# A change to a kernel

A Trainium2 kernel in raw Bass. Each change is traced through the code before it is run; then its result is given, and at the end why.

## The inputs

From the reference program:

~~~python
kernel_name = 'mk_seq_preln_d2_jaxref_r4_9a7f6c'
~~~

The reference program's inputs, by name, type and shape:

~~~text
L0_attn_hidden_states: float32 [2, 2048, 256]
L0_attn_Wq: float32 [256, 256]
L0_attn_bq: float32 [256]
L0_attn_Wk: float32 [256, 256]
L0_attn_bk: float32 [256]
L0_attn_Wv: float32 [256, 256]
L0_attn_bv: float32 [256]
L0_attn_Wo: float32 [256, 256]
L0_attn_bo: float32 [256]
L0_attn_rel_bias: float32 [32, 16]
L0_ffn_gate_w: float32 [8, 256]
L0_ffn_lb_bias: float32 [8]
L0_ffn_w1: float32 [8, 256, 256]
L0_ffn_w2: float32 [8, 256, 256]
L0_ffn_cfc: float32 [256, 256]
L0_ffn_cproj: float32 [256, 256]
L1_attn_Wq: float32 [256, 256]
L1_attn_Wk: float32 [64, 256]
L1_attn_Wv: float32 [64, 256]
L1_attn_Wo: float32 [256, 256]
L1_attn_q_gain: float32 [16]
L1_attn_pair_mix: float32 [8, 2, 2]
L1_ffn_w_gate: float32 [704, 256]
L1_ffn_w_up: float32 [704, 256]
L1_ffn_w_down: float32 [256, 704]
~~~

## The kernel

This version passes the check below. Parts that the changes do not touch are left out, as marked.

~~~python
from contextlib import ExitStack
import numpy as np
import concourse.bass as bass
from concourse import mybir
ALU = mybir.AluOpType
ACT = mybir.ActivationFunctionType
AX = mybir.AxisListType
F32 = mybir.dt.float32
BF16 = mybir.dt.bfloat16
I32 = mybir.dt.int32
U32 = mybir.dt.uint32
P = 128
# ... lines 13 to 15 left out
TPC = CH // P
# ... lines 17 to 30 left out
START = 1
# ... lines 32 to 44 left out
        self.eng, self.sem, self.per, self.base, self.n = eng, sem, per, done * per, 0
# ... lines 46 to 55 left out
class Norm:
# ... lines 57 to 77 left out
    def normalise(self, dve, c, st, x, s_xhat_free, n_free):
# ... lines 79 to 82 left out
        for t in range(TPC):
            dve.tensor_scalar(self.xhat[:, t], x[:, t], self.mv[:, t, 0:1], self.rstd[:, t:t + 1],
                              ALU.subtract, ALU.mult).then_inc(self.s_xhat, 1)
# ... lines 86 to 95 left out
def phase_qkv(nc, k, X_d, Wq, bq, Wk, bk, Wv, bv, rel_bias):
    with ExitStack() as ctx:
# ... lines 98 to 100 left out
        sem = lambda name: new_semaphore(nc, ctx, sems, name)
# ... lines 102 to 174 left out
        def _(pool):
# ... lines 176 to 178 left out
            for b in range(B):
                for cls in range(2):
                    pool.dma_start(k.LS[b * NH:(b + 1) * NH, cls],
                                   line[:, cls * D:(cls + 1) * D].unsqueeze(1).to_broadcast([NH, P, D])).then_inc(s_lstored, 16)
                pool.dma_start(k.BC[b * NG:(b + 1) * NG].rearrange("g c j -> (g c j)").unsqueeze(0),
# ... lines 184 to 186 left out
        def _(dve):
            dve.wait_ge(s_w, START + 16 * NLOAD)
            dve.tensor_scalar(bqs[:, :], bqk[:, 0], HD ** -0.5, None, ALU.mult).then_inc(s_bqs, 1)
# ... lines 190 to 195 left out
            dve.tensor_scalar(far[:, :, :, :], far[:, :, :, :], BIAS_GAIN, None, ALU.mult).then_inc(s_far, 1)
# ... lines 197 to 292 left out
def phase_attention(nc, k, Wgu, Wd):
# ... lines 294 to 315 left out
    with ExitStack() as ctx:
# ... lines 317 to 319 left out
        sem = lambda name: new_semaphore(nc, ctx, sems, name)
# ... lines 321 to 432 left out
        def _(pool):
            for par in range(2):
                pool.memset(kk[KR:KR + NPART, par].rearrange("r j t -> r (j t)"), 1.0).then_inc(s_ones, 1)
            def body(par, pair, more, more2):
                g = pair * 2 + par
                pool.wait_ge(s_kv[par], START + (pair + 1) * 16 * (2 + HG))
                for n, (qc, kt, pi) in enumerate(tiles):
                    if n in banded:
# ... lines 441 to 443 left out
                        pool.tensor_tensor(tile, tile, ee[:, par, 2 * pi:2 * pi + 2, e:e + hi - lo], ALU.mult).then_inc(s_band, 1)
# ... lines 445 to 462 left out
        def _(dve):
# ... lines 464 to 468 left out
            def shifts(par, g):
# ... lines 470 to 475 left out
                for side in range(2):
                    st.mark(dve.tensor_tensor(sh[:, :, side].rearrange("p c (j q) -> p c j q", j=HG),
                                              far[:, side].unsqueeze(1).unsqueeze(3).to_broadcast([P, CPB, HG, TPC]), m, ALU.subtract))
# ... lines 479 to 596 left out
def phase_experts(nc, k, X_in, X_out, Wo, bo, gate, lb, w1, w2):
# ... lines 598 to 602 left out
    with ExitStack() as ctx:
# ... lines 604 to 606 left out
        sem = lambda name: new_semaphore(nc, ctx, sems, name)
# ... lines 608 to 684 left out
        def _(pool):
            def add_bias(par, pair):
                pool.wait_ge(s_ld[par], START + (pair + 1) * 32)
                pool.tensor_tensor(x_sb[:, par], x_sb[:, par], bo_sb[:, :].unsqueeze(1).to_broadcast([P, TPC, D]), ALU.add).then_inc(s_bias, 1)
            def body(par, pair, more):
                c = pair * 2 + par
                for e in range(NX):
                    for m in range(KH):
                        pool.wait_ge(s_relu, START + c * NH2 + KH * e + m + 1)
                        pool.wait_ge(s_out, START + c * NOUT + max(e - 1, 0) * TPC)
                        pool.tensor_tensor(hh[:, e % 2, m], rl[:, m], rl[:, m], ALU.mult).then_inc(s_sq, 1)
# ... lines 696 to 734 left out
        def _(dve):
# ... lines 736 to 738 left out
            def attention_out(n, st):
                for t in range(TPC):
# ... lines 741 to 744 left out
                    dve.tensor_tensor(att[:, t].rearrange("p (h e) -> p h e", e=HD), heads[:, :, 0:HD],
                                      rec[:, t].unsqueeze(2).to_broadcast([P, NH, HD]), ALU.mult).then_inc(s_att, 1)
# ... lines 747 to 758 left out
            def gates(par, n, st):
# ... lines 760 to 762 left out
                st.mark(dve.tensor_tensor(z[:, :, :], lg[:, :, :], lb_sb[:, :].unsqueeze(1).to_broadcast([P, TPC, NE]), ALU.add))
# ... lines 764 to 772 left out
                for i in range(TOPK):
                    st.mark(dve.tensor_tensor(oh[:, i], iota[:, :].unsqueeze(1).to_broadcast([P, TPC, NE]),
                                              idf[:, :, i:i + 1].to_broadcast([P, TPC, NE]), ALU.is_equal))
# ... lines 776 to 779 left out
                st.mark(dve.tensor_tensor(ws[:, :, :], sg[:, :, :], mask[:, :, :], ALU.mult))
# ... lines 781 to 787 left out
                dve.tensor_tensor(we[:, par], ws[:, :, :], tot[:, 2].unsqueeze(2).to_broadcast([P, TPC, NE]), ALU.mult).then_inc(s_we, 1)
                st.end()
            def accumulate(par, c, e):
                for t in range(TPC):
                    dve.wait_ge(s_out, START + c * NOUT + e * TPC + t + 1)
                    if e < NE:
                        ins = dve.scalar_tensor_tensor(out=x_sb[:, par, t], in0=ps_o[:, t % 2, 0:D], scalar=we[:, par, t, e:e + 1],
                                                       in1=x_sb[:, par, t], op0=ALU.mult, op1=ALU.add)
# ... lines 796 to 887 left out
                        if e == 1:
                            turn_sums(1 - par, pair + par, c + 1)
                        if e == 2:
                            turn_att(c + 1)
                        if e == 3:
                            project(c + 1)
                        if e == 5:
                            transpose_tiles(pe, c + 1, norm, ps_t, ident, s_at1, c + 2, s_tp)
                        if e == 6:
                            gate_scores(1 - par, c + 1)
            pe.wait_ge(s_w, START + 16 * 6)
            turn_sums(0, 0, 0)
            turn_att(0)
            project(0)
            transpose_tiles(pe, 0, norm, ps_t, ident, s_at1, 1, s_tp)
            gate_scores(0, 0)
            pe.wait_ge(s_wx, START + 32)
            pairs(pe, body)
def phase_local(nc, k, X_in, X_out, Wq, Wk, Wv, Wo, gain, mix):
    NQ, NKV = 16, 4
    REP = NQ // NKV
    NHD = NQ + NKV
    QKV = (NHD + NKV) * HD
    W = 64
    PAD = 32
    RMS_EPS = 1e-6
    SAFE = 60.0
    with ExitStack() as ctx:
        sb = lambda name, shape, dt=F32: ctx.enter_context(nc.sbuf_tensor(name, shape, dt))
        psum = lambda name, shape: ctx.enter_context(nc.psum_tensor(name, shape, F32))
        sems = []
        sem = lambda name: new_semaphore(nc, ctx, sems, name)
        ident = sb("d_ident", [P, P])
        w_sb = sb("d_w", [P, KD, QKV])
        wo = sb("d_wo", [P, KD, D])
        gain_sb = sb("d_gain", [P, NQ])
        g20 = sb("d_scale", [P, NHD])
        shf = sb("d_shift", [P, 3, NQ])
        mix_sb = sb("d_mix", [P, NQ // 2, 2, 2])
        maskd = sb("d_mask", [P, P])
        maskp = sb("d_mask_prev", [P, W])
        x_sb = sb("d_x", [P, 2, TPC, D])
        x_add = sb("d_x_add", [P, TPC, D])
        tab = sb("d_tab", [P, 2, TPC, 2 * HD])
        pm = sb("d_mask_first", [P, 2, W])
        norm = Norm(nc, ctx, sems, "d")
        xT = sb("d_xT", [P, KD, CH])
        qk = sb("d_qk", [P, TPC, NHD * HD])
        sq = sb("d_sq", [P, TPC, NHD * HD])
        ss = sb("d_ss", [P, 5, TPC, NHD])
        nrm = sb("d_nrm", [P, TPC, NHD * HD])
        t1 = sb("d_t1", [P, TPC, NHD * HD])
        t2 = sb("d_t2", [P, TPC, NHD * HD])
        qp = sb("d_qp", [P, TPC, REP, NKV, PAD])
        kp = sb("d_kp", [P, TPC, NKV, PAD])
        qT = sb("d_qT", [P, 2, TPC, REP * P])
        kz = sb("d_kz", [P, 2, NKV, TPC + 1, P])
        vn = sb("d_vn", [P, 2, TPC + 1, NKV, VW])
        pd = sb("d_pd", [P, 2, 2, 2, REP * P])
        pq = sb("d_pq", [P, 2, 2, 2, REP * W])
        yT = sb("d_yT", [P, REP * P])
        small = sb("d_small_pool", [1, 2])
        rec = sb("d_rec", [P, TPC, REP * NKV])
        yn = sb("d_yn", [P, TPC, D])
        ma = sb("d_mix_a", [P, TPC, D])
        mb = sb("d_mix_b", [P, TPC, D])
        zz = sb("d_z", [P, TPC, D])
        zT = sb("d_zT", [P, KD, CH])
        ps_a = psum("d_ps_a", [P, 2, CH])
        ps_b = psum("d_ps_b", [P, 2, CH])
        ps_d = psum("d_ps_d", [P, 2, CH])
        ps_p = psum("d_ps_p", [P, CH])
        ps_y = psum("d_ps_y", [P, CH])
        s_w, s_set, s_pre = sem("d_w_loaded"), sem("d_set"), sem("d_prepared")
        s_ld, s_st = [sem("d_ld0"), sem("d_ld1")], sem("d_stored")
        s_res = sem("d_x_add_loaded")
        s_dve, s_pool = sem("d_dve_steps"), sem("d_pool_steps")
        s_tp, s_xT0, s_xT1 = sem("d_transposed"), sem("d_xT0_ready"), sem("d_xT1_ready")
        s_proj, s_qkv, s_sq, s_ms, s_rt, s_rr = sem("d_projected"), sem("d_qkv_ready"), sem("d_squares"), sem("d_mean_square"), sem("d_root"), sem("d_scales_ready")
        s_nrm, s_rope, s_qt, s_qT, s_kt = sem("d_normed"), sem("d_rotated"), sem("d_q_turned"), sem("d_qT_ready"), sem("d_k_turned")
        s_kT0, s_kT1, s_slot = sem("d_kT0_ready"), sem("d_kT1_ready"), sem("d_previous_ready")
        s_d, s_p, s_ed, s_ep = sem("d_scores"), sem("d_scores_prev"), sem("d_exp"), sem("d_exp_prev")
        s_md, s_mp, s_pv, s_y = sem("d_masked"), sem("d_masked_prev"), sem("d_pv"), sem("d_y_copied")
        s_yt, s_yn, s_z, s_zt = sem("d_y_turned"), sem("d_y_normed"), sem("d_mixed"), sem("d_z_turned")
        s_zT0, s_zT1, s_o, s_add = sem("d_zT0_ready"), sem("d_zT1_ready"), sem("d_out_ready"), sem("d_added")
        start_semaphores(nc, sems)
        block = ctx.enter_context(nc.Block())
        NW = 9
        @block.sync
        def _(sp):
            def load(par, pair):
                c = pair * 2 + par
                sp.dma_start(x_sb[:, par], X_in[bass.ds(c * CH, CH), :].rearrange("(t p) d -> p t d", p=P)).then_inc(s_ld[par], 16)
            def load_tables(par, pair):
                c = pair * 2 + par
                sp.dma_start(tab[:, par].rearrange("p t n -> p (t n)"), k.rope_d[bass.ds(c % CPB, 1)].squeeze(0)).then_inc(s_ld[par], 16)
                sp.dma_start(pm[:, par], k.first_d[bass.ds(c % CPB, 1)].squeeze(0)).then_inc(s_ld[par], 16)
            def body(par, pair, more):
                c = pair * 2 + par
                if not isinstance(pair, int):
                    sp.wait_ge(norm.s_xhat, START + (c + 1) * TPC)
                    load(par, pair + 1)
                    sp.wait_ge(s_rope, START + c + 1)
                    sp.wait_ge(s_mp, START + c * 8 + 2)
                    load_tables(par, pair + 1)
                sp.wait_ge(s_st, START + c * 16)
                sp.dma_start(x_add[:, :, :], X_in[bass.ds(c * CH, CH), :].rearrange("(t p) d -> p t d", p=P)).then_inc(s_res, 16)
                sp.wait_ge(s_add, START + (c + 1) * TPC)
                sp.dma_start(X_out[bass.ds(c * CH, CH), :].rearrange("(t p) d -> p t d", p=P), x_add[:, :, :]).then_inc(s_st, 16)
            sp.dma_start(ident[:, :], k.ident_d).then_inc(s_w, 16)
            load(0, 0)
            load_tables(0, 0)
            load(1, 0)
            load_tables(1, 0)
            at = 0
            for w in (Wq, Wk, Wv):
                n = w.shape[1]
                sp.dma_start(w_sb[:, :, at:at + n], w.rearrange("(k p) m -> p k m", p=P)).then_inc(s_w, 16)
                at += n
            sp.dma_start(wo[:, :, :], Wo.rearrange("(k p) m -> p k m", p=P)).then_inc(s_w, 16)
            sp.dma_start(gain_sb[:, :], gain.partition_broadcast(P)).then_inc(s_w, 16)
            sp.dma_start(mix_sb[:, :, :, :].rearrange("p a b c -> p (a b c)"), mix.rearrange("a b c -> (a b c)").partition_broadcast(P)).then_inc(s_w, 16)
            sp.dma_start(maskd[:, :], k.mask_d).then_inc(s_w, 16)
            sp.dma_start(maskp[:, :], k.first_d[1]).then_inc(s_w, 16)
            pairs(sp, body)
            sp.wait_ge(s_st, START + 16 * NC)
        @block.gpsimd
        def _(pool):
            pool.memset(kz[:, :, :, :, :].rearrange("p a g t n -> p (a g t n)"), 0.0).then_inc(s_set, 1)
            pool.memset(vn[:, :, :, :, :].rearrange("p a t g n -> p (a t g n)"), 1.0).then_inc(s_set, 1)
            pool.memset(qp[:, :, :, :, :].rearrange("p t j g n -> p (t j g n)"), 0.0).then_inc(s_set, 1)
            pool.memset(kp[:, :, :, :].rearrange("p t g n -> p (t g n)"), 0.0).then_inc(s_set, 1)
            pool.memset(small[:, :], 0.0).then_inc(s_set, 1)
            pool.wait_ge(s_set, START + 5)
            pool.memset(kp[:, :, :, HD:HD + 1].rearrange("p t g n -> p (t g) n"), 1.0).then_inc(s_set, 1)
            pool.wait_ge(s_w, START + 16 * NW)
            def previous(par, n):
                pool.wait_ge(s_kT0, START + n * 2)
                pool.wait_ge(s_kT1, START + n * 2)
                pool.wait_ge(s_qkv, START + n * TPC)
                pool.tensor_tensor(small[:, 1:2], small[:, 0:1], small[:, 0:1], ALU.add)
                pool.tensor_copy(kz[:, par, :, 0], kz[:, 1 - par, :, TPC])
                pool.tensor_copy(vn[:, par, 0], vn[:, 1 - par, TPC]).then_inc(s_slot, 1)
            def squares(n):
                pool.wait_ge(s_qkv, START + n * TPC + TPC)
                pool.tensor_tensor(sq[:, :, :], qk[:, :, :], qk[:, :, :], ALU.mult).then_inc(s_sq, 1)
            def scale(n):
                pool.wait_ge(s_rr, START + n + 1)
                pool.wait_ge(s_rope, START + n)
                pool.tensor_tensor(nrm[:, :, :].rearrange("p t (h e) -> p (t h) e", e=HD), qk[:, :, :].rearrange("p t (h e) -> p (t h) e", e=HD),
                                   ss[:, 4].rearrange("p t h -> p (t h)").unsqueeze(2).to_broadcast([P, TPC * NHD, HD]), ALU.mult).then_inc(s_nrm, 1)
            def mask_prev(par, c, t, u):
                pool.wait_ge(s_ep, START + c * 8 + 2 * t + u + 1)
                m = pm[:, par] if t == 0 else maskp[:, :]
                tile = pq[:, t % 2, u].rearrange("p g (j q) -> p (g j) q", q=W)
                pool.tensor_tensor(tile, tile, m.unsqueeze(1).to_broadcast([P, 2 * REP, W]), ALU.mult).then_inc(s_mp, 1)
            def mix_pairs(c):
                st = Steps(pool, s_pool, 2, c)
                pool.wait_ge(s_yn, START + (c + 1) * TPC)
                for i, out in enumerate((ma, mb)):
                    for t in range(TPC):
                        y = yn[:, t].rearrange("p (a i e) -> p a i e", i=2, e=HD)[:, :, i]
                        ins = pool.tensor_tensor(out[:, t].rearrange("p (a o e) -> p a o e", o=2, e=HD), y.unsqueeze(2).to_broadcast([P, NQ // 2, 2, HD]),
                                                 mix_sb[:, :, :, i].unsqueeze(3).to_broadcast([P, NQ // 2, 2, HD]), ALU.mult)
                    st.mark(ins)
                st.wait()
                st.end()
                pool.wait_ge(s_zt, START + c)
                pool.tensor_tensor(zz[:, :, :], ma[:, :, :], mb[:, :, :], ALU.add).then_inc(s_z, 1)
            def body(par, pair, more):
                c = pair * 2 + par
                mask_prev(par, c, 2, 0)
                if more:
# ... lines 1061 to 1067 stand in the diff
                mix_pairs(c)
                if more:
                    for t in range(2):
                        for u in range(2):
                            mask_prev(1 - par, c + 1, t, u)
            squares(0)
            scale(0)
            pool.wait_ge(s_qkv, START + TPC)
            pool.memset(vn[:, 0, 0].rearrange("p g n -> p (g n)"), 1.0).then_inc(s_slot, 1)
            for t in range(2):
                for u in range(2):
                    mask_prev(0, 0, t, u)
            pairs(pool, body)
        @block.scalar
        def _(act):
            def copy_x(n):
                act.wait_ge(s_tp, START + n + 1)
                act.activation(xT[:, 0], ps_a[:, 0], ACT.Copy).then_inc(s_xT0, 1)
            def copy_qkv(par, n):
                act.wait_ge(s_nrm, START + n)
                for t in range(TPC):
                    act.wait_ge(s_proj, START + n * TPC + t + 1)
                    act.activation(vn[:, par, t + 1, :, 0:HD], ps_a[:, t % 2, NHD * HD:QKV].rearrange("p (g e) -> p g e", e=HD), ACT.Copy)
                    act.activation(qk[:, t], ps_a[:, t % 2, 0:NHD * HD], ACT.Copy).then_inc(s_qkv, 1)
            def root(n):
                act.wait_ge(s_ms, START + n + 1)
                act.activation(ss[:, 2], ss[:, 1], ACT.Sqrt).then_inc(s_rt, 1)
            def copy_q(par, n):
                for t in range(TPC):
                    act.wait_ge(s_qt, START + n * TPC + t + 1)
                    act.activation(qT[:, par, t], ps_a[:, t % 2], ACT.Copy).then_inc(s_qT, 1)
            def copy_k(par, n):
                act.wait_ge(s_kt, START + n + 1)
                for g in range(0, 2):
                    act.activation(kz[PAD * g:PAD * g + PAD, par, g, 1:TPC + 1], ps_a[PAD * g:PAD * g + PAD, 0].rearrange("p (t n) -> p t n", n=P),
                                   ACT.Copy).then_inc(s_kT0, 1)
            def exps(c, t, u):
                i = c * 8 + 2 * t + u
                act.wait_ge(s_d, START + i + 1)
                act.wait_ge(s_pv, START + c * TPC + max(t - 1, 0))
                act.activation(pd[:, t % 2, u], ps_d[:, :, :], ACT.Exp).then_inc(s_ed, 1)
                act.wait_ge(s_p, START + i + 1)
                act.activation(pq[:, t % 2, u].rearrange("p g n -> p (g n)"), ps_p[:, :], ACT.Exp).then_inc(s_ep, 1)
            def copy_y(c, t):
                act.wait_ge(s_pv, START + c * TPC + t + 1)
                act.wait_ge(s_yt, START + c * TPC + t)
                act.activation(yT[:, :], ps_y[:, :], ACT.Copy).then_inc(s_y, 1)
            def copy_z(c):
                act.wait_ge(s_zt, START + c + 1)
                act.activation(zT[:, 0], ps_b[:, 0], ACT.Copy).then_inc(s_zT0, 1)
            def body(par, pair, more):
                c = pair * 2 + par
                if more:
                    norm.on_scalar(act, c + 1)
                copy_y(c, 0)
                exps(c, 2, 0)
                if more:
                    copy_x(c + 1)
                    copy_qkv(1 - par, c + 1)
                exps(c, 2, 1)
                copy_y(c, 1)
                exps(c, 3, 0)
                if more:
                    root(c + 1)
                exps(c, 3, 1)
                copy_y(c, 2)
                copy_y(c, 3)
                if more:
                    copy_q(1 - par, c + 1)
                    copy_k(1 - par, c + 1)
                    exps(c + 1, 0, 0)
                    exps(c + 1, 0, 1)
                    exps(c + 1, 1, 0)
                copy_z(c)
                if more:
                    exps(c + 1, 1, 1)
            act.wait_ge(s_set, START + 6)
            norm.on_scalar(act, 0)
            copy_x(0)
            copy_qkv(0, 0)
            root(0)
            copy_q(0, 0)
            copy_k(0, 0)
            for t in range(2):
                for u in range(2):
                    exps(0, t, u)
            pairs(act, body)
        @block.vector
        def _(dve):
            RMS, ROT = 2, 3
            def steps(n):
                return Steps(dve, s_dve, Norm.STEPS + RMS + ROT, n)
            def copy_x(n):
                dve.wait_ge(s_tp, START + n + 1)
                dve.tensor_copy(xT[:, 1], ps_a[:, 1]).then_inc(s_xT1, 1)
            def mean_squares(n, st):
                dve.wait_ge(s_sq, START + n + 1)
                st.mark(dve.tensor_reduce(ss[:, 0], sq[:, :, :].rearrange("p t (h e) -> p t h e", e=HD), AX.X, ALU.add))
                st.wait()
                dve.tensor_scalar(ss[:, 1], ss[:, 0], 1.0 / HD, RMS_EPS, ALU.mult, ALU.add).then_inc(s_ms, 1)
            def scales(n, st):
                dve.wait_ge(s_rt, START + n + 1)
                st.mark(dve.reciprocal(ss[:, 3], ss[:, 2]))
                st.wait()
                dve.wait_ge(s_nrm, START + n)
                dve.tensor_tensor(ss[:, 4], ss[:, 3], g20[:, :].unsqueeze(1).to_broadcast([P, TPC, NHD]), ALU.mult).then_inc(s_rr, 1)
            def rotate(par, n, st):
                dve.wait_ge(s_nrm, START + n + 1)
                v = lambda a: a[:, :, :].rearrange("p t (h e) -> p t h e", e=HD)
                cs = lambda lo, hi: tab[:, par, :, lo:hi].unsqueeze(2).to_broadcast([P, TPC, NHD, hi - lo])
                half = HD // 2
                st.mark(dve.tensor_tensor(v(t1), v(nrm), cs(0, HD), ALU.mult))
                st.mark(dve.tensor_tensor(v(t2)[:, :, :, 0:half], v(nrm)[:, :, :, half:HD], cs(HD, HD + half), ALU.mult))
                st.mark(dve.tensor_tensor(v(t2)[:, :, :, half:HD], v(nrm)[:, :, :, 0:half], cs(HD + half, 2 * HD), ALU.mult))
                st.wait()
                dve.wait_ge(s_kt, START + n)
                for t in range(TPC):
                    dve.tensor_tensor(qp[:, t, :, :, 0:HD].rearrange("p j g e -> p g j e"), t1[:, t, 0:NQ * HD].rearrange("p (g j e) -> p g j e", g=NKV, e=HD),
                                      t2[:, t, 0:NQ * HD].rearrange("p (g j e) -> p g j e", g=NKV, e=HD), ALU.add)
                dve.tensor_tensor(kp[:, :, :, 0:HD], t1[:, :, NQ * HD:].rearrange("p t (g e) -> p t g e", e=HD),
                                  t2[:, :, NQ * HD:].rearrange("p t (g e) -> p t g e", e=HD), ALU.add).then_inc(s_rope, 1)
                st.end()
            def copy_k(par, n):
                dve.wait_ge(s_kt, START + n + 1)
                for g in range(2, 4):
                    dve.tensor_copy(kz[PAD * g:PAD * g + PAD, par, g, 1:TPC + 1], ps_a[PAD * g:PAD * g + PAD, 0].rearrange("p (t n) -> p t n", n=P)).then_inc(s_kT1, 1)
            def mask(c, t, u):
# ... lines 1195 to 1200 stand in the diff
                dve.reciprocal(rec[:, t], y[:, :, HD]).then_inc(s_pre, 1)
                dve.wait_ge(s_pre, START + 5 + c * TPC + t + 1)
                dve.tensor_tensor(yn[:, t].rearrange("p (g j e) -> p j g e", g=NKV, e=HD), ps_b[:, t % 2].rearrange("p (j g e) -> p j g e", j=REP, e=PAD)[:, :, :, 0:HD],
                                  rec[:, t].rearrange("p (j g) -> p j g", j=REP).unsqueeze(3).to_broadcast([P, REP, NKV, HD]), ALU.mult).then_inc(s_yn, 1)
            def copy_z(c):
                dve.wait_ge(s_zt, START + c + 1)
                dve.tensor_copy(zT[:, 1], ps_b[:, 1]).then_inc(s_zT1, 1)
            def add(c):
                dve.wait_ge(s_res, START + (c + 1) * 16)
                for t in range(TPC):
                    dve.wait_ge(s_o, START + c * TPC + t + 1)
                    dve.tensor_tensor(x_add[:, t], ps_b[:, t % 2, 0:D], x_add[:, t], ALU.add).then_inc(s_add, 1)
            def body(par, pair, more):
                c = pair * 2 + par
                st = steps(c + 1)
                if more:
                    dve.wait_ge(s_ld[1 - par], START + (pair + par + 1) * 48)
                    norm.statistics(dve, c + 1, st, x_sb[:, 1 - par])
                    norm.normalise(dve, c + 1, st, x_sb[:, 1 - par], s_tp, c + 1)
                    copy_x(c + 1)
                mask(c, 2, 0)
                norm_y(c, 0)
                mask(c, 2, 1)
                if more:
                    mean_squares(c + 1, st)
                mask(c, 3, 0)
                if more:
# ... lines 1228 to 1233 stand in the diff
                norm_y(c, 3)
                if more:
                    copy_k(1 - par, c + 1)
                    mask(c + 1, 0, 0)
                    mask(c + 1, 0, 1)
                    mask(c + 1, 1, 0)
                copy_z(c)
                add(c)
                if more:
                    mask(c + 1, 1, 1)
            dve.wait_ge(s_w, START + 16 * NW)
            dve.wait_ge(s_set, START + 6)
            dve.memset(g20[:, NQ:NHD], 1.0).then_inc(s_pre, 1)
            dve.tensor_scalar(g20[:, 0:NQ], gain_sb[:, :], HD ** -0.5, None, ALU.mult).then_inc(s_pre, 1)
            dve.tensor_scalar(shf[:, 0], gain_sb[:, :], HD ** 0.5, None, ALU.mult).then_inc(s_pre, 1)
            dve.wait_ge(s_pre, START + 3)
            dve.scalar_tensor_tensor(out=shf[:, 1], in0=shf[:, 0], scalar=-1.0, in1=shf[:, 0], op0=ALU.mult, op1=ALU.min).then_inc(s_pre, 1)
            dve.wait_ge(s_pre, START + 4)
            dve.tensor_scalar(shf[:, 2], shf[:, 1], SAFE, 0.0, ALU.add, ALU.min).then_inc(s_pre, 1)
            dve.wait_ge(s_pre, START + 5)
            for t in range(TPC):
                dve.tensor_copy(qp[:, t, :, :, HD].rearrange("p j g -> p g j"), shf[:, 2].rearrange("p (g j) -> p g j", g=NKV))
            st = steps(0)
            dve.wait_ge(s_ld[0], START + 48)
            norm.statistics(dve, 0, st, x_sb[:, 0])
            norm.normalise(dve, 0, st, x_sb[:, 0], s_tp, 0)
            copy_x(0)
            mean_squares(0, st)
            scales(0, st)
            rotate(0, 0, st)
            copy_k(0, 0)
            for t in range(2):
                for u in range(2):
                    mask(0, t, u)
            pairs(dve, body)
        @block.tensor
        def _(pe):
            def project(n):
                pe.wait_ge(s_xT0, START + n + 1)
                pe.wait_ge(s_xT1, START + n + 1)
                for t in range(TPC):
                    pe.wait_ge(s_qkv, START + n * TPC + max(t - 1, 0))
                    for kd in range(KD):
                        last = pe.matmul(ps_a[:, t % 2, 0:QKV], xT[:, kd, t * P:(t + 1) * P], w_sb[:, kd], start=(kd == 0), stop=(kd == KD - 1))
                    last.then_inc(s_proj, 1)
            def turn_q(n):
                pe.wait_ge(s_qkv, START + n * TPC + TPC)
                pe.wait_ge(s_rope, START + n + 1)
                for t in range(TPC):
                    pe.wait_ge(s_qT, START + n * TPC + max(t - 1, 0))
                    for j in range(REP):
                        last = pe.transpose(ps_a[:, t % 2, j * P:(j + 1) * P], qp[:, t, j].rearrange("p g n -> p (g n)"), ident[:, :])
                    last.then_inc(s_qt, 1)
            def turn_k(n):
                pe.wait_ge(s_qT, START + n * TPC + TPC - 1)
                for t in range(TPC):
                    last = pe.transpose(ps_a[:, 0, t * P:(t + 1) * P], kp[:, t].rearrange("p g n -> p (g n)"), ident[:, :])
                last.then_inc(s_kt, 1)
            def scores(par, c, t, u):
                i = c * 8 + 2 * t + u
                if t == 0 and u == 0:
                    pe.wait_ge(s_qT, START + (c + 1) * TPC)
                    pe.wait_ge(s_kT0, START + (c + 1) * 2)
                    pe.wait_ge(s_kT1, START + (c + 1) * 2)
                    pe.wait_ge(s_slot, START + c + 1)
                pe.wait_ge(s_ed, START + i)
                for g in range(2 * u, 2 * u + 2):
                    last = pe.matmul(ps_d[:, g % 2], kz[:, par, g, t + 1], qT[:, par, t], start=True, stop=True)
                last.then_inc(s_d, 1)
                pe.wait_ge(s_ep, START + i)
                for g in range(2 * u, 2 * u + 2):
                    last = pe.matmul(ps_p[:, (g % 2) * REP * W:(g % 2 + 1) * REP * W], kz[:, par, g, t],
                                     qT[:, par, t].rearrange("p (j q) -> p j q", q=P)[:, :, 0:W], start=True, stop=True)
                last.then_inc(s_p, 1)
            def products(par, c, t):
                pe.wait_ge(s_md, START + c * 8 + 2 * t + 2)
                pe.wait_ge(s_mp, START + c * 8 + 2 * t + 2)
                pe.wait_ge(s_y, START + c * TPC + t)
                for g in range(NKV):
                    pe.matmul(ps_y[VW * g:VW * g + VW, :], vn[:, par, t + 1, g], pd[:, t % 2, g // 2, g % 2], start=True, stop=False, skip_group_check=True)
                for g in range(NKV):
                    last = pe.matmul(ps_y[VW * g:VW * g + VW, :].rearrange("p (j q) -> p j q", q=P)[:, :, 0:W], vn[:, par, t, g],
                                     pq[:, t % 2, g // 2, g % 2].rearrange("p (j q) -> p j q", q=W), start=False, stop=True, skip_group_check=True)
                last.then_inc(s_pv, 1)
            def turn_y(c, t):
                pe.wait_ge(s_y, START + c * TPC + t + 1)
                if t < 2:
                    pe.wait_ge(s_add, START + c * TPC)
                else:
                    pe.wait_ge(s_yn, START + c * TPC + t - 1)
                for j in range(REP):
                    last = pe.transpose(ps_b[:, t % 2, j * P:(j + 1) * P], yT[:, j * P:(j + 1) * P], ident[:, :])
                last.then_inc(s_yt, 1)
            def output(c):
                pe.wait_ge(s_yn, START + (c + 1) * TPC)
                pe.wait_ge(s_z, START + c + 1)
                for t in range(TPC):
                    for kd in range(KD):
                        last = pe.transpose(ps_b[:, kd, t * P:(t + 1) * P], zz[:, t, kd * P:(kd + 1) * P], ident[:, :])
                last.then_inc(s_zt, 1)
                pe.wait_ge(s_zT0, START + c + 1)
                pe.wait_ge(s_zT1, START + c + 1)
                for t in range(TPC):
                    pe.wait_ge(s_add, START + c * TPC + max(t - 1, 0))
                    for kd in range(KD):
                        last = pe.matmul(ps_b[:, t % 2, 0:D], zT[:, kd, t * P:(t + 1) * P], wo[:, kd], start=(kd == 0), stop=(kd == KD - 1))
                    last.then_inc(s_o, 1)
            def body(par, pair, more):
                c = pair * 2 + par
                products(par, c, 0)
                scores(par, c, 2, 0)
                if more:
                    pe.wait_ge(s_kT0, START + (c + 1) * 2)
                    transpose_tiles(pe, c + 1, norm, ps_a, ident, s_kT1, (c + 1) * 2, s_tp)
                turn_y(c, 0)
                if more:
                    project(c + 1)
                scores(par, c, 2, 1)
                products(par, c, 1)
                scores(par, c, 3, 0)
                turn_y(c, 1)
                scores(par, c, 3, 1)
                products(par, c, 2)
                turn_y(c, 2)
                products(par, c, 3)
                if more:
                    turn_q(c + 1)
                turn_y(c, 3)
                if more:
                    turn_k(c + 1)
                    scores(1 - par, c + 1, 0, 0)
                    scores(1 - par, c + 1, 0, 1)
                    scores(1 - par, c + 1, 1, 0)
                output(c)
                if more:
                    scores(1 - par, c + 1, 1, 1)
            pe.wait_ge(s_w, START + 16 * NW)
            transpose_tiles(pe, 0, norm, ps_a, ident, s_kT1, 0, s_tp)
            project(0)
            turn_q(0)
            turn_k(0)
            for t in range(2):
                for u in range(2):
                    scores(0, 0, t, u)
            pairs(pe, body)
class Fp4:
    BLOCK = 16
    SHORT = 1.0 - 2.0 ** -24
    MAGIC = 1.5 * 2.0 ** 22
    EXPONENT = 0x7F800000
    @classmethod
    def blocks(cls, a):
        return a.rearrange("p (b e) -> p b e", e=cls.BLOCK)
    @classmethod
    def scales(cls, dve, st, x, small):
        st.mark(dve.tensor_reduce(small[:, 0], cls.blocks(x), AX.X, ALU.max, apply_absolute_value=True))
        st.wait()
        st.mark(dve.tensor_scalar(small[:, 1], small[:, 0], 1.0 / 6.0, 1e-12, ALU.mult, ALU.max))
        st.wait()
        st.mark(dve.reciprocal(small[:, 2], small[:, 1]))
        st.wait()
        return dve.tensor_scalar(small[:, 3], small[:, 2], cls.SHORT, None, ALU.mult)
    @classmethod
    def times(cls, eng, out, x, scale):
        n = scale.shape[-1]
        return eng.tensor_tensor(cls.blocks(out), cls.blocks(x), scale.unsqueeze(2).to_broadcast([P, n, cls.BLOCK]), ALU.mult)
    @classmethod
    def round(cls, dve, st, xn, m):
        st.mark(dve.tensor_scalar(m.bitcast(I32), xn.bitcast(I32), cls.EXPONENT, None, ALU.bitwise_and))
        st.wait()
        st.mark(dve.tensor_scalar(m, m, 1.0, cls.MAGIC, ALU.max, ALU.mult))
# ... lines 1405 to 1409 left out
def phase_fp4(nc, k, X_in, X_out, I2, IW):
# ... lines 1411 to 1416 left out
    with ExitStack() as ctx:
# ... lines 1418 to 1420 left out
        sem = lambda name: new_semaphore(nc, ctx, sems, name)
# ... lines 1422 to 1560 left out
        def _(dve):
# ... lines 1562 to 1571 left out
            def h_scales(i, b, st):
                for a in range(2):
# ... lines 1574 to 1576 left out
                    dve.tensor_tensor(h[:, b, at], ps_u[:, a, 0:HALF], sg[:, b, at], ALU.mult).then_inc(s_h, 1)
# ... lines 1578 to 1704 left out
    before = (kq + P < window).astype(np.float32)[:, :window]
# ... lines 1706 to 1771 left out
~~~

## The check

Each version is built for the chip and then run in the instruction-level simulator with its race detector on. The run must end, and the outputs must be finite and agree with the reference within bounds. A version can fail by a data race, a semaphore race, a deadlock, NaN or inf, wrong values, a read of memory that it has not written, or a refusal by the build. The simulator fills memory that was never written with NaN and refuses most reads of bytes that still belong to an earlier tile. The race detector takes semaphore waits and drains, with what follows from them, as order. Queue order serves between TensorE's matmuls and transposes, except in the row-tile case below; on another engine it does not order a compute instruction's write after an earlier compute instruction's read, whatever the distance. It also counts as data races, when nothing orders them, two engines on one PSUM bank and 32-partition quadrant, reads included; two matmuls from different row tiles of one tiling mode into one bank and quadrant; and two Pool instructions in which different Q7 cores both read or both write the same 16 partitions, the cores being counted from each operand's start partition. A wait on an engine's compute instruction covers its earlier compute instructions. Most reads of SBUF or PSUM bytes last written under another tensor's name are refused, padding included.

## Change 1, to the kernel above

~~~diff
--- before.py
+++ after.py
@@ -1061,7 +1061,6 @@
                     squares(c + 1)
                 mask_prev(par, c, 2, 1)
                 mask_prev(par, c, 3, 0)
-                mask_prev(par, c, 3, 1)
                 if more:
                     scale(c + 1)
                     previous(1 - par, c + 1)
@@ -1195,6 +1194,10 @@
                 dve.wait_ge(s_ed, START + c * 8 + 2 * t + u + 1)
                 tile = pd[:, t % 2, u].rearrange("p g (j q) -> p (g j) q", q=P)
                 dve.tensor_tensor(tile, tile, maskd[:, :].unsqueeze(1).to_broadcast([P, 2 * REP, P]), ALU.mult).then_inc(s_md, 1)
+            def mask_prev(c):
+                dve.wait_ge(s_ep, START + c * 8 + 2 * (TPC - 1) + 2)
+                tile = pq[:, (TPC - 1) % 2, 1].rearrange("p g (j q) -> p (g j) q", q=W)
+                dve.tensor_tensor(tile, tile, maskp[:, :].unsqueeze(1).to_broadcast([P, 2 * REP, W]), ALU.mult).then_inc(s_mp, 1)
             def norm_y(c, t):
                 dve.wait_ge(s_yt, START + c * TPC + t + 1)
                 y = ps_b[:, t % 2].rearrange("p (n e) -> p n e", e=PAD)
@@ -1228,6 +1231,7 @@
                     scales(c + 1, st)
                 norm_y(c, 1)
                 mask(c, 3, 1)
+                mask_prev(c)
                 norm_y(c, 2)
                 if more:
                     rotate(1 - par, c + 1, st)
~~~

### Trace

1. Diff, hunk by hunk.
   - Hunk 1 removes Pool's `mask_prev(par, c, 3, 1)`: its wait on `s_ep`, its in-place multiply on `pq[:, 1, 1]`, its increment of `s_mp`.
   - Hunk 2 defines a DVE `mask_prev(c)`: waits `s_ep >= START + 8c + 8`, multiplies `pq[:, 1, 1]` by `maskp`, increments `s_mp`.
   - Hunk 3 calls it on DVE between `mask(c, 3, 1)` and `norm_y(c, 2)`.

2. Constants. `turn_y` and `max(t - 1, 0)` run over TPC tiles, and the literal `norm_y(c, 3)` beside `(c + 1) * TPC` gives TPC = 4. So `2 * (TPC - 1) + 2` = 8 and `(TPC - 1) % 2` = 1. The old Pool call with t=3, u=1 waited on 8c + 6 + 1 + 1 = 8c + 8 and used `maskp` because t is not 0. Same tile, same mask, same threshold.

3. Operand legality. `tile` is SBUF, [128, 8, 64] when REP = 16/4 = 4 and W = 64. `maskp[:, :].unsqueeze(1)` is broadcast to [P, 8, W]. Both inputs are SBUF and start at partition 0, and the form matches DVE's existing `mask`. `maskp` is loaded under `s_w`, and DVE begins with `dve.wait_ge(s_w, START + 16 * NW)`. The bytes of `pq[:, 1, 1]` come from ACT's `exps(c, 3, 1)`, whose increment is the 8c+8th of `s_ep`. That read is covered.

4. Does DVE block for ever? `exps(c, 3, 1)` needs `scores(c, 3, 1)`, `s_pv >= START + 4c + 2` and, earlier on ACT, `root(c + 1)`, fed by DVE's `mean_squares`, which precedes the new call. PE reaches `scores(3, 1)` after `products(c, 1)` and `turn_y(c, 1)`. `turn_y(c, 1)` wants only `s_y` and `s_add >= START + 4c`. Nothing there wants the new increment, so no cycle appears.

5. Who now increments `s_mp`? Within chunk c, Pool posts (0,0) to (1,1), then (2,0), (2,1), (3,0); DVE posts (3,1). PE's `products` waits for `START + 8c + 2t + 2`: 8c+6 for t=2, 8c+8 for t=3. The t=2 wait is meant to cover Pool's (2,0) and (2,1). Can DVE's increment be one of the two?

6. Chunk 0, START = 1. After the prologue masks `s_mp` = 5. `products(0, 2)` waits for 7. Pool (2,0) makes it 6. Pool then runs `squares(1)`, then (2,1). For DVE's (3,1), its predecessors include:
   - `mean_squares(1)` waits on `s_sq`, which proves Pool passed (2,0) and `squares(1)`, but not (2,1), which follows.
   - `scales(1)` waits on `s_rt` and `s_nrm >= START + 1`, the latter from `scale(0)`, earlier still.
   - `norm_y(0, 1)` waits on `s_yt`, from `turn_y(0, 1)`.
   - `s_ep >= 9` comes from ACT, which needs `s_d`, `s_p` and `s_pv >= 3`, i.e. `products(0, 1)`, whose own wait was `s_mp >= 5`.
   None waits for Pool's (2,1). On PE, `scores(0, 3, 1)` stands before `products(0, 2)`, so no `s_mp >= 7` wait has been passed either.

7. Consequently, with Pool late in `squares(1)` or (2,1), DVE's increment takes `s_mp` from 6 to 7. `products(0, 2)` proceeds and reads `pq[:, 0, 1]` while Pool's (2,1) multiply on it is pending. The threshold can be met by different increments. A middle chunk is the same at 8c + 6. In the last chunk `more` is false and `squares` and `mean_squares` are absent, so even (2,0) is not ordered before DVE's (3,1).

8. Other `s_mp` waits. The t=3 wait for 8c+8 needs all four second-half increments, provided chunk c+1 cannot contribute. Pool's (c+1, 0, 0) needs `s_ep` from `exps(c+1, 0, 0)`, whose scores follow `products(c, 3)` on PE. That is closed. SP's wait for 8c+2 counts increments after the previous chunk's full eight, all from Pool: (c,0,0) and (c,0,1). DVE's (c,3,1) needs scores issued after `products(c, 1)`, which already waited for 8c+4, so it cannot serve there.

9. Rewriting `pq[:, 1, 1]` in the next chunk: `exps(c+1, 1, 1)` waits `s_pv >= START + 4(c+1)`, meaning `products(c, 3)` finished, behind the 8c+8 wait. Closed.

10. Weighing. The arithmetic is equivalent and the total count unchanged, so no hang and no legality fault is expected. The fault is two engines raising `s_mp` without mutual order while PE waits on an intermediate value. It also implies a data race on `pq[:, 0, 1]`, but its origin and the thing met first is the ambiguous wait at `products(c, 2)`. The forecast is a semaphore race, with a data race report as the nearest alternative.

Verdict before the run: it fails with a semaphore race (chance of passing: 4 in 100).

### Result

The version failed with a semaphore race.

~~~text
SemaphoreRace: DVE (I-18998) increments semaphore 213:d_masked_prev from 8 to 9 and is not ordered after PE (I-19567)'s wait for it >= 7, which can be met by Pool (I-18216) (incremented it to 7) and also by this update: on hardware the wait may pass after either.
~~~

## Trying a fix

Step 6 found it: the wait for 7 is chunk 0's `products(0, 2)`, met by Pool's (2,1); DVE's (3,1), here 8 to 9, is unordered. DVE must first wait for all seven Pool increments, which keeps one count and every threshold.

~~~diff
--- before.py
+++ after.py
@@ -1197,4 +1197,5 @@
             def mask_prev(c):
                 dve.wait_ge(s_ep, START + c * 8 + 2 * (TPC - 1) + 2)
+                dve.wait_ge(s_mp, START + c * 8 + 2 * (TPC - 1) + 1)
                 tile = pq[:, (TPC - 1) % 2, 1].rearrange("p g (j q) -> p (g j) q", q=W)
                 dve.tensor_tensor(tile, tile, maskp[:, :].unsqueeze(1).to_broadcast([P, 2 * REP, W]), ALU.mult).then_inc(s_mp, 1)
~~~

DVE's increment now follows Pool's (3,0), hence every increment that the 8c + 6 wait counts. Pool's next increments follow `products(c, 3)`, so they cannot serve the new wait early. The new risk is a deadlock: Pool's (3,0) needs `squares(c + 1)` and `exps(c, 3, 0)`, both fed by DVE work before the new call, so no cycle appears. Totals and space stay unchanged. Left-out lines leave a small doubt. Chance of passing: 93 in 100.

The patched version passed the check.

The pass confirms that the new wait on `s_mp` closes the race and brings no deadlock in the simulator; the patched version was not run on a chip. It cures the fault but adds more order than needed. "DVE must first wait for all seven" is false: six cover Pool's (2,1), so DVE gives up its overlap with Pool's (3,0). The forecast's `squares(c + 1)` stands only under `more`. No other printed wait needs mending.

## Why change 1 failed

The rule, from the race detector: an increment that a wait did not count is safe when ordered after that wait or after the increments it counted. Before the change, Pool's program order gave the latter. On a chip with Pool late, PE could read `pq[:, 0, 1]` before or during its masking; the Trainium skill's architecture overview calls such unsynced access a real hazard. That interleaving was not run.

The trace in hindsight. The forecast was right, and steps 6 and 7 decided it. One detail of step 7 is false: where `more` is true, Pool cannot still be in `squares(1)` when DVE increments, because `mean_squares(1)` stands earlier on DVE and waits on `s_sq`, as step 6 says; only a late (2,1) opens the gap. The result settles the doubt in step 10 about which report comes first. The implied data race on `pq[:, 0, 1]` was not reported. Step 7's claim for the last chunk, that even (2,0) is unordered, agrees with the code, but no run shows it.

To carry over. When one of several counted steps moves to another engine but keeps its semaphore, check every wait on it: each increment that a `>=` wait does not count, moved or not, is safe when ordered after the increments that it counts, or after the wait itself. An unchanged total shows nothing about this.
